# Layer 2 gather: evacuation of the projected edge features from PSUM moved from VectorE to ScalarE, through an SBUF staging buffer

A Trainium2 kernel in raw Bass, reviewed for correctness before it was run.

## The reference

~~~python
import numpy as np
import jax
import jax.numpy as jnp
def _softmax(x, axis=-1):
    return jax.nn.softmax(x, axis=axis)
def _gelu(x):
    return jax.nn.gelu(x, approximate=True)
def _silu(x):
    return jax.nn.silu(x)
def _sigmoid(x):
    return jax.nn.sigmoid(x)
def _layernorm(x, axis=-1, eps=1e-05):
    m = jnp.mean(x, axis=axis, keepdims=True)
    v = jnp.var(x, axis=axis, keepdims=True)
    return (x - m) / jnp.sqrt(v + eps)
def _scatter_add(tgt, idx, src, axis=0):
    return tgt.at[idx].add(src)
def _segment_sum(src, seg, n):
    return jax.ops.segment_sum(src, seg, n)
kernel_name = 'mk_gnn_preln_d4_gnn_r32_3f9e62'
def setup_inputs(seed: int=0):
    np.random.seed(seed)
    _w = jnp.asarray
    def _rec_inputs():
        import jax
        import jax.numpy as jnp
        _gk = jax.random.key(seed)
        x = -0.000202 + 1 * jax.random.normal(jax.random.fold_in(_gk, 1), (3125, 64), jnp.float32)
        _s = jax.random.randint(jax.random.fold_in(_gk, 2), (25000,), 0, 3125, jnp.int32)
        _d = jax.random.randint(jax.random.fold_in(_gk, 3), (25000,), 0, 3125, jnp.int32)
        _loop = jnp.arange(3125, dtype=jnp.int32)
        src = jnp.concatenate([_s, _d, _loop])
        dst = jnp.concatenate([_d, _s, _loop])
        _o = jnp.argsort(dst, stable=True)
        src = src[_o]
        dst = dst[_o]
        edge_attr_32 = -5.16925e-05 + 1.00005 * jax.random.normal(jax.random.fold_in(_gk, 13), (53125, 32), jnp.float32)
        edge_attr_64 = -8.16379e-05 + 0.999858 * jax.random.normal(jax.random.fold_in(_gk, 14), (53125, 64), jnp.float32)
        edge_weight = jax.random.uniform(jax.random.fold_in(_gk, 16), (53125,), jnp.float32, 0.0, 0.999999)
        edge_weight_n2 = jax.random.uniform(jax.random.fold_in(_gk, 17), (53125,), jnp.float32, 0.0, 0.999999)
        return (x, src, dst, edge_attr_32, edge_attr_64, edge_weight, edge_weight_n2)
    x, src, dst, edge_attr_32, edge_attr_64, edge_weight, edge_weight_n2 = _rec_inputs()
    def _L0_gnn_setup():
        import jax, jax.numpy as jnp
        import numpy as np
        N_NODES = 3125
        N_EDGES = 100000
        EDGE_OUT = 32
        HID = 128
        NODE_OUT = 64
        N_GRAPHS = 16
        key = jax.random.key(seed)
        ks = jax.random.split(key, 9)
        x = jax.random.normal(ks[0], (N_NODES, 64), dtype=jnp.float32)
        edge_index = jax.random.randint(ks[1], (2, N_EDGES), 0, N_NODES, dtype=jnp.int64)
        edge_attr = jax.random.normal(ks[2], (N_EDGES, EDGE_OUT), dtype=jnp.float32)
        u = jax.random.normal(ks[3], (N_GRAPHS, 1), dtype=jnp.float32)
        batch = jnp.sort(jax.random.randint(ks[4], (N_NODES,), 0, N_GRAPHS, dtype=jnp.int64))
        d_in = 3 * EDGE_OUT + 1
        W1 = jax.random.normal(ks[5], (d_in, HID), dtype=jnp.float32) / np.sqrt(d_in)
        b1 = jnp.zeros((HID,), dtype=jnp.float32)
        W2 = jax.random.normal(ks[6], (HID, NODE_OUT), dtype=jnp.float32) / np.sqrt(HID)
        b2 = jnp.zeros((NODE_OUT,), dtype=jnp.float32)
        return {'x': x, 'edge_index': edge_index, 'edge_attr': edge_attr, 'u': u, 'batch': batch, 'W1': W1, 'b1': b1, 'W2': W2, 'b2': b2}
    _L0_gnn_all = _L0_gnn_setup()
    _L0_gnn_in = {k: v for k, v in _L0_gnn_all.items() if k in ('u', 'W1', 'b1', 'W2', 'b2')}
    del _L0_gnn_all
    def _L1_gnn_setup():
        import jax, jax.numpy as jnp
        import numpy as np
        N, DIM, H, E = (50000, 64, 8, 25000)
        NEG_SLOPE = 0.2
        key = jax.random.key(seed)
        ks = jax.random.split(key, 6)
        x = jax.random.normal(ks[0], (N, DIM), dtype=jnp.float32)
        edge_index = jax.random.randint(ks[1], (2, E), 0, N, dtype=jnp.int32)
        W = jax.random.normal(ks[2], (DIM, H * DIM), dtype=jnp.float32) * (1.0 / np.sqrt(DIM))
        att_src = jax.random.normal(ks[3], (H, DIM), dtype=jnp.float32) * (1.0 / np.sqrt(DIM))
        att_dst = jax.random.normal(ks[4], (H, DIM), dtype=jnp.float32) * (1.0 / np.sqrt(DIM))
        bias = jnp.zeros((DIM,), dtype=jnp.float32)
        return {'x': x, 'edge_index': edge_index, 'W': W, 'att_src': att_src, 'att_dst': att_dst, 'bias': bias}
    _L1_gnn_all = _L1_gnn_setup()
    _L1_gnn_in = {k: v for k, v in _L1_gnn_all.items() if k in ('W', 'att_src', 'att_dst', 'bias')}
    del _L1_gnn_all
    def _L2_gnn_setup():
        import jax, jax.numpy as jnp
        import numpy as np
        N_NODES = 3125
        N_EDGES = 50000
        D = 64
        def _segment_mean(data, segment_ids, num_segments):
            num = jax.ops.segment_sum(data, segment_ids, num_segments=num_segments)
            den = jax.ops.segment_sum(jnp.ones_like(data), segment_ids, num_segments=num_segments)
            return num / (1e-06 + den)
        key = jax.random.key(seed)
        ks = jax.random.split(key, 10)
        s = 1.0 / np.sqrt(D)
        return {'node_emb': jax.random.normal(ks[0], (N_NODES, D), jnp.float32), 'edge_emb': jax.random.normal(ks[1], (N_EDGES, D), jnp.float32), 'W1_msg': jax.random.normal(ks[2], (3 * D, D), jnp.float32) * s, 'b1_msg': jnp.zeros((D,), jnp.float32), 'W2_msg': jax.random.normal(ks[3], (D, D), jnp.float32) * s, 'b2_msg': jnp.zeros((D,), jnp.float32), 'W1_upd': jax.random.normal(ks[4], (2 * D, D), jnp.float32) * s, 'b1_upd': jnp.zeros((D,), jnp.float32), 'W2_upd': jax.random.normal(ks[5], (D, D), jnp.float32) * s, 'b2_upd': jnp.zeros((D,), jnp.float32), 'senders': jax.random.randint(ks[6], (N_EDGES,), 0, N_NODES), 'receivers': jax.random.randint(ks[7], (N_EDGES,), 0, N_NODES)}
    _L2_gnn_all = _L2_gnn_setup()
    _L2_gnn_in = {k: v for k, v in _L2_gnn_all.items() if k in ('W1_msg', 'b1_msg', 'W2_msg', 'b2_msg', 'W1_upd', 'b1_upd', 'W2_upd', 'b2_upd')}
    del _L2_gnn_all
    def _L3_gnn_setup():
        import jax, jax.numpy as jnp
        import numpy as np
        N, E, D_IN, D_OUT = (2048, 32768, 64, 64)
        EPS = 1e-08
        key = jax.random.key(seed)
        ks = jax.random.split(key, 8)
        h = jax.random.normal(ks[0], (N, D_IN), dtype=jnp.float32)
        edge_index = jax.random.randint(ks[1], (2, E), 0, N, dtype=jnp.int64 if jax.config.jax_enable_x64 else jnp.int32)
        adj_v = jax.random.uniform(ks[2], (E,), dtype=jnp.float32)
        deg_v = jax.random.uniform(ks[3], (E,), dtype=jnp.float32)
        W = jax.random.normal(ks[4], (D_IN, D_OUT), dtype=jnp.float32) / np.sqrt(D_IN)
        b = jax.random.normal(ks[5], (D_OUT,), dtype=jnp.float32) * 0.01
        deg_coeff = jnp.array([0.5, 0.0], dtype=jnp.float32)
        coeff_param = jnp.zeros((3,), dtype=jnp.float32)
        scale_param = 2.0 * jnp.ones((1,), dtype=jnp.float32)
        return {'h': h, 'edge_index': edge_index, 'adj_v': adj_v, 'deg_v': deg_v, 'W': W, 'b': b, 'deg_coeff': deg_coeff, 'coeff_param': coeff_param, 'scale_param': scale_param}
    _L3_gnn_all = _L3_gnn_setup()
    _L3_gnn_in = {k: v for k, v in _L3_gnn_all.items() if k in ('W', 'b', 'deg_coeff', 'coeff_param', 'scale_param')}
    del _L3_gnn_all
    return {'x': x, 'src': src, 'dst': dst, 'edge_attr_32': edge_attr_32, 'edge_attr_64': edge_attr_64, 'edge_weight': edge_weight, 'edge_weight_n2': edge_weight_n2, 'L0_gnn_u': _L0_gnn_in['u'], 'L0_gnn_W1': _L0_gnn_in['W1'], 'L0_gnn_b1': _L0_gnn_in['b1'], 'L0_gnn_W2': _L0_gnn_in['W2'], 'L0_gnn_b2': _L0_gnn_in['b2'], 'L1_gnn_W': _L1_gnn_in['W'], 'L1_gnn_att_src': _L1_gnn_in['att_src'], 'L1_gnn_att_dst': _L1_gnn_in['att_dst'], 'L1_gnn_bias': _L1_gnn_in['bias'], 'L2_gnn_W1_msg': _L2_gnn_in['W1_msg'], 'L2_gnn_b1_msg': _L2_gnn_in['b1_msg'], 'L2_gnn_W2_msg': _L2_gnn_in['W2_msg'], 'L2_gnn_b2_msg': _L2_gnn_in['b2_msg'], 'L2_gnn_W1_upd': _L2_gnn_in['W1_upd'], 'L2_gnn_b1_upd': _L2_gnn_in['b1_upd'], 'L2_gnn_W2_upd': _L2_gnn_in['W2_upd'], 'L2_gnn_b2_upd': _L2_gnn_in['b2_upd'], 'L3_gnn_W': _L3_gnn_in['W'], 'L3_gnn_b': _L3_gnn_in['b'], 'L3_gnn_deg_coeff': _L3_gnn_in['deg_coeff'], 'L3_gnn_coeff_param': _L3_gnn_in['coeff_param'], 'L3_gnn_scale_param': _L3_gnn_in['scale_param']}
def reference(x, src, dst, edge_attr_32, edge_attr_64, edge_weight, edge_weight_n2, L0_gnn_u, L0_gnn_W1, L0_gnn_b1, L0_gnn_W2, L0_gnn_b2, L1_gnn_W, L1_gnn_att_src, L1_gnn_att_dst, L1_gnn_bias, L2_gnn_W1_msg, L2_gnn_b1_msg, L2_gnn_W2_msg, L2_gnn_b2_msg, L2_gnn_W1_upd, L2_gnn_b1_upd, L2_gnn_W2_upd, L2_gnn_b2_upd, L3_gnn_W, L3_gnn_b, L3_gnn_deg_coeff, L3_gnn_coeff_param, L3_gnn_scale_param):
    import jax
    import jax.numpy as jnp
    def _L0_gnn_ref(x, edge_index, edge_attr, u, batch, W1, b1, W2, b2):
        import jax, jax.numpy as jnp
        import numpy as np
        N_NODES = 3125
        N_EDGES = 100000
        EDGE_OUT = 32
        HID = 128
        NODE_OUT = 64
        N_GRAPHS = 16
        N = x.shape[0]
        row = edge_index[0]
        seg_sum = jax.ops.segment_sum(edge_attr, row, num_segments=N)
        seg_max = jax.ops.segment_max(edge_attr, row, num_segments=N)
        cnt = jax.ops.segment_sum(jnp.ones((edge_attr.shape[0], 1), edge_attr.dtype), row, num_segments=N)
        seg_mean = seg_sum / jnp.maximum(cnt, 1.0)
        seg_max = jnp.where(cnt > 0, seg_max, 0.0)
        h = jnp.concatenate([seg_sum, seg_max, seg_mean, u[batch]], axis=1)
        h = jax.nn.relu(h @ W1 + b1)
        return h @ W2 + b2
    def _L1_gnn_ref(x, edge_index, W, att_src, att_dst, bias):
        import jax, jax.numpy as jnp
        import numpy as np
        N, DIM, H, E = (50000, 64, 8, 25000)
        NEG_SLOPE = 0.2
        n = x.shape[0]
        loops = jnp.arange(n, dtype=edge_index.dtype)
        src = jnp.concatenate([edge_index[0], loops])
        dst = jnp.concatenate([edge_index[1], loops])
        h = (x @ W).reshape(n, H, DIM)
        a_src = jnp.einsum('nhc,hc->nh', h, att_src)
        a_dst = jnp.einsum('nhc,hc->nh', h, att_dst)
        logits = jax.nn.leaky_relu(a_src[src] + a_dst[dst], negative_slope=NEG_SLOPE)
        seg_max = jax.ops.segment_max(logits, dst, num_segments=n)
        seg_max = jnp.where(jnp.isfinite(seg_max), seg_max, 0.0)
        e = jnp.exp(logits - seg_max[dst])
        denom = jax.ops.segment_sum(e, dst, num_segments=n)
        alpha = e / denom[dst]
        msg = h[src] * alpha[:, :, None]
        out = jax.ops.segment_sum(msg, dst, num_segments=n)
        return out.mean(axis=1) + bias
    def _L2_gnn_ref(node_emb, edge_emb, W1_msg, b1_msg, W2_msg, b2_msg, W1_upd, b1_upd, W2_upd, b2_upd, senders, receivers):
        import jax, jax.numpy as jnp
        import numpy as np
        N_NODES = 3125
        N_EDGES = 50000
        D = 64
        def _segment_mean(data, segment_ids, num_segments):
            num = jax.ops.segment_sum(data, segment_ids, num_segments=num_segments)
            den = jax.ops.segment_sum(jnp.ones_like(data), segment_ids, num_segments=num_segments)
            return num / (1e-06 + den)
        sender_emb = node_emb[senders]
        receiver_emb = node_emb[receivers]
        msg_in = jnp.concatenate([edge_emb, sender_emb, receiver_emb], axis=-1)
        h = jax.nn.silu(msg_in @ W1_msg + b1_msg)
        edge_messages = h @ W2_msg + b2_msg
        node_messages = _segment_mean(edge_messages, receivers, node_emb.shape[0])
        upd_in = jnp.concatenate([node_emb, node_messages], axis=-1)
        hu = jax.nn.silu(upd_in @ W1_upd + b1_upd)
        new_node_emb = hu @ W2_upd + b2_upd
        return new_node_emb
    def _L3_gnn_ref(h, edge_index, adj_v, deg_v, W, b, deg_coeff, coeff_param, scale_param):
        import jax, jax.numpy as jnp
        import numpy as np
        N, E, D_IN, D_OUT = (2048, 32768, 64, 64)
        EPS = 1e-08
        n_nodes = h.shape[0]
        Wh = h @ W + b
        row, col = (edge_index[0], edge_index[1])
        sc = jax.nn.softplus(deg_coeff[0] * deg_v + deg_coeff[1])
        Wr = Wh[row]
        Wc = Wh[col]
        dot = jnp.sum(Wr * Wc, axis=-1)
        nr = jnp.sqrt(jnp.sum(Wr * Wr, axis=-1))
        nc = jnp.sqrt(jnp.sum(Wc * Wc, axis=-1))
        sim = dot / jnp.maximum(nr * nc, EPS)
        sim_pos = jax.nn.relu(sim)
        sim_neg = -jax.nn.relu(-sim)
        no_diag = (row != col).astype(Wh.dtype)
        base = adj_v * sc * no_diag
        prop_pos = jax.ops.segment_sum((base * sim_pos)[:, None] * Wc, row, num_segments=n_nodes)
        prop_neg = jax.ops.segment_sum((base * sim_neg)[:, None] * Wc, row, num_segments=n_nodes)
        coeff = jax.nn.softmax(coeff_param)
        scale = jax.nn.softplus(scale_param)
        return scale * (coeff[0] * prop_pos + coeff[1] * prop_neg + coeff[2] * Wh)
    edge_index = jnp.stack([src, dst])
    batch0 = jnp.zeros((3125,), jnp.int32)
    h = jnp.maximum(_layernorm(x, axis=-1), 0.0)
    x = x + _L0_gnn_ref(h, edge_index, edge_attr_32, L0_gnn_u, batch0, L0_gnn_W1, L0_gnn_b1, L0_gnn_W2, L0_gnn_b2)
    h = jnp.maximum(_layernorm(x, axis=-1), 0.0)
    x = x + _L1_gnn_ref(h, edge_index, L1_gnn_W, L1_gnn_att_src, L1_gnn_att_dst, L1_gnn_bias)
    h = jnp.maximum(_layernorm(x, axis=-1), 0.0)
    x = x + _L2_gnn_ref(h, edge_attr_64, L2_gnn_W1_msg, L2_gnn_b1_msg, L2_gnn_W2_msg, L2_gnn_b2_msg, L2_gnn_W1_upd, L2_gnn_b1_upd, L2_gnn_W2_upd, L2_gnn_b2_upd, src, dst)
    h = jnp.maximum(_layernorm(x, axis=-1), 0.0)
    x = x + _L3_gnn_ref(h, edge_index, edge_weight, edge_weight_n2, L3_gnn_W, L3_gnn_b, L3_gnn_deg_coeff, L3_gnn_coeff_param, L3_gnn_scale_param)
    return x
_drawn_inputs = setup_inputs
def setup_inputs(seed=0):
    import zlib
    import numpy as np
    out = dict(_drawn_inputs(seed))
    spreads = {'L0_gnn_b1': (0.0, 0.1),
     'L0_gnn_b2': (0.0, 0.1),
     'L1_gnn_bias': (0.0, 0.1),
     'L2_gnn_b1_msg': (0.0, 0.573),
     'L2_gnn_b2_msg': (0.0, 0.322),
     'L2_gnn_b1_upd': (0.0, 0.1),
     'L2_gnn_b2_upd': (0.0, 0.1),
     'L3_gnn_coeff_param': (0.0, 0.1)}
    factors = {'edge_weight_n2': 2.797,
     'L1_gnn_att_src': 6.726,
     'L1_gnn_att_dst': 44.54,
     'L3_gnn_b': 3.973,
     'L0_gnn_u': 2.817}
    for name, (base, spread) in spreads.items():
        noise = np.random.default_rng([zlib.crc32(name.encode()), seed]).standard_normal(out[name].shape)
        drawn = base * np.exp(spread * noise) if base else spread * noise
        out[name] = jnp.asarray(drawn.astype(out[name].dtype))
    for name, factor in factors.items():
        out[name] = (out[name] * factor).astype(out[name].dtype)
    return out
~~~

## The kernel before

This version passed the check below.

Parts that the change does not touch are left out, as marked.

~~~python
import concourse.bass as bass
from concourse import mybir
from contextlib import ExitStack
F32 = mybir.dt.float32
BF16 = mybir.dt.bfloat16
I32 = mybir.dt.int32
ALU = mybir.AluOpType
ACT = mybir.ActivationFunctionType
AX = mybir.AxisListType
P = 128
N = 3125
E = 53125
NT = 25
NP = NT * P
M = N + E
J = 440
L = P * J
SORT_W = 512
SORT_L = P * SORT_W
CP = L // SORT_W
TB = 44
NBLK = J // TB
RING = 2
BIG = 3.4028235e38
KEY_ONE = 1 << 28
D = 64
H = 8
WIN = 16
NWIN = 196
ACC_W = 200
IB = 14
BODIES = 46
ITEMS = IB * BODIES
R0 = 36
RE = 66
# ... lines 36 to 57 left out
def build(nc, a, out):
    top = ExitStack()
    with top:
        K = Kern()
        K.nc, K.a, K.out = nc, a, out
        K.semaphores = []
        def sb(n, s, d=F32):
            return top.enter_context(nc.sbuf_tensor(n, s, d))
        def dram(n, s, d=F32):
            return nc.dram_tensor(n, s, d, kind="Internal").ap()
# ... lines 68 to 103 left out
        with Phase(K, "ep") as ph:
            ring = Ring(ph, RE, I32)
            with nc.sbuf_tensor("F", [CP, H, SORT_W], F32) as K.F, \
                    nc.sbuf_tensor("item_rel", [P, ITEMS], F32) as K.item_rel, \
                    nc.sbuf_tensor("sel", [P, 4, ITEMS], F32) as K.sel:
                with nc.sbuf_tensor("atp", [P, J, 2 * H], F32) as K.atp:
# ... lines 110 to 112 left out
                with nc.sbuf_tensor("acc", [P, ACC_W, D + 1], F32) as K.acc:
                    with nc.sbuf_tensor("item_ex", [P, H, ITEMS], F32) as K.item_ex:
# ... lines 115 to 121 left out
        with nc.sbuf_tensor("wh", [P, NT, R3], F32) as K.wh:
# ... lines 123 to 128 left out
class Step:
# ... lines 130 to 133 left out
    def __exit__(self, kind, *rest):
        if kind is None and self.meet:
            ET = mybir.EngineType
# ... lines 137 to 150 left out
class Phase:
# ... lines 152 to 158 left out
    def sb(self, n, s, d=F32):
        return self.st.enter_context(self.nc.sbuf_tensor(f"{self.name}_{n}", s, d))
    def ps(self, n, s=(P, 512), d=F32):
        return self.st.enter_context(self.nc.psum_tensor(f"{self.name}_{n}", list(s), d))
    def sem(self, n):
        s = self.nc.alloc_semaphore(name=f"{self.name}_{n}")
        self.K.semaphores.append(s)
        return s
    def sems(self, *names):
        return [self.sem(n) for n in names]
def sort_keys(K, name, nodes, key, first=False, pairs=False, alone=False):
    nc = K.nc
    W = SORT_W
    with Phase(K, "sort" + name) as ph:
        raw = ph.sb("raw", [P, W], I32)
        other = ph.sb("other", [P, 2, W], I32) if pairs else None
        X = [ph.sb("x0", [P, W]), ph.sb("x1", [P, W])]
# ... lines 176 to 184 left out
        with Step(nc, pool_ahead=not first) as block:
            @block.gpsimd
            def _(pool):
                if first:
# ... lines 189 to 192 left out
                    nc.gpsimd.affine_select(out=K.ident[:, :], in_=K.ident[:, :], compare_op=ALU.not_equal, fill=1.0,
                                            base=0, pattern=[[-1, P]], channel_multiplier=1)
                    nc.gpsimd.iota(K.pcol[:, :], [[1, 1]], base=0, channel_multiplier=1).then_inc(consts, 1)
                    nc.gpsimd.iota(K.iot[:, :], [[1, NP]], base=0, channel_multiplier=0, allow_small_or_imprecise_dtypes=True)
                    nc.gpsimd.memset(K.lower[:, :], 0.0).then_inc(cleared, 1)
# ... lines 198 to 201 left out
            def _(dve):
# ... lines 203 to 209 left out
                if first:
                    dve.wait_ge(consts, 1)
                dve.wait_ge(loaded, 48 if pairs else 16)
                for b in range(7):
                    did(nc.vector.tensor_scalar(bits[:, b:b + 1], K.pcol[:, :], b, 1, ALU.logical_shift_right, ALU.bitwise_and))
# ... lines 215 to 228 left out
                for k in range(1, 17):
# ... lines 230 to 240 left out
                    for b in range(k - 1, -1, -1):
                        if k >= 10 and b in (k - 1, 8):
                            swaps.append((cur, spare, n))
                            if alone:
                                dve.wait_ge(turned, len(swaps))
                                did(nc.vector.tensor_copy(spare[:, :], turn_ps[(len(swaps) - 1) % 2][:, :]))
                                settle()
# ... lines 248 to 260 left out
            def _(pe):
                if first:
                    pe.wait_ge(consts, 1)
                for m, (c, t, at) in enumerate(swaps):
                    pe.wait_ge(step, at)
                    for g in range(4):
                        last = nc.tensor.transpose(turn_ps[m % 2][:, g * P:(g + 1) * P], c[:, g * P:(g + 1) * P], K.ident[:, :])
                    last.then_inc(turned, 1)
            @block.scalar
            def _(act):
                for m, (c, t, at) in enumerate(() if alone else swaps):
                    act.wait_ge(turned, m + 1)
                    nc.scalar.copy(t[:, :], turn_ps[m % 2][:, :]).then_inc(swapped, 1)
            @block.sync
            def _(sp):
# ... lines 276 to 284 left out
                sp.dma_start(key.rearrange("(p f) -> p f", p=P), raw[:, :]).then_inc(stored, 16)
                sp.wait_ge(stored, 48 if first else 16)
def list_setup(K, by):
    nc = K.nc
    HI, LO = 50, 64
# ... lines 290 to 433 left out
def gather_rounds(nc, pool, ring, table, idx, freed, taken=None):
# ... lines 435 to 456 left out
    rounds(pool, body, NBLK // ring.size)
def seg_masks(v, keep, js, kb, mb=None, nb=None, mk=None):
    v.tensor_copy(kb[:, :], keep[:, js])
    v.drain()
# ... lines 461 to 616 left out
def node_dense(K, name, feat, F, w1, hid, func, b1, w2, put, w1d=None, pool_ahead=False):
# ... lines 618 to 620 left out
    with Phase(K, name) as ph:
# ... lines 622 to 631 left out
        C = D if two else hid
        with Step(nc, pool_ahead) as block:
# ... lines 634 to 644 left out
            def _(pe):
                for t in range(n_groups + 2):
                    if t < n_groups:
                        w, n = groups[t]
                        if t >= 2:
                            pe.wait_ge(moved, t - 1)
                        for k in range(n):
                            last = nc.tensor.transpose(pa[t % 2][0:F, k * P:(k + 1) * P], feat[:, w + k, :], K.ident[:, :])
                        last.then_inc(turned, 1)
                    if t == 1 and nl:
                        pe.wait_ge(loaded, 16 * nl)
                    if 1 <= t <= n_groups:
                        u = t - 1
                        n = groups[u][1]
                        pe.wait_ge(moved, u + 1)
                        if two:
                            if u >= 2:
# ... lines 662 to 680 left out
            def _(act):
                for t in range(n_groups + 1):
                    if t < n_groups:
                        n = groups[t][1]
                        act.wait_ge(turned, t + 1)
                        if t >= 2:
                            act.wait_ge(first if two else second, t - 1)
                        nc.scalar.copy(ft[:, t % 2, 0:n * P], pa[t % 2][0:F, 0:n * P]).then_inc(moved, 1)
                    if two and t == 1:
                        act.wait_ge(loaded, 16 * nl)
# ... lines 691 to 698 left out
            def _(dve):
                for t, (w, n) in enumerate(groups):
                    dve.wait_ge(second, t + 1)
                    put(nc.vector, slice(w, w + n), pc[t % 2][:, 0:n * C].rearrange("p (w c) -> p w c", c=C)).then_inc(used, 1)
def normalise(K, name, pool_ahead=False):
    nc = K.nc
# ... lines 705 to 736 left out
def layer0_finish(K):
# ... lines 738 to 771 left out
    with Phase(K, "t1") as ph:
        W = ph.sb("W", [D, H, D])
        at = ph.sb("at", [D, 2, H, D])
        V = ph.sb("V", [D, 2 * H])
# ... lines 776 to 778 left out
        with Step(nc, True) as block:
            @block.sync
            def _(sp):
                sp.dma_start(W[:, :, :], K.a["L1_gnn_W"].rearrange("k (h c) -> k h c", h=H)).then_inc(loaded, 16)
                for i, n in enumerate(("L1_gnn_att_src", "L1_gnn_att_dst")):
                    sp.dma_start(at[:, i], K.a[n].unsqueeze(0).to_broadcast([D, H, D])).then_inc(loaded, 16)
            @block.vector
            def _(dve):
# ... lines 787 to 809 left out
def edge_gathers(K, ph, ring):
# ... lines 811 to 813 left out
    with Step(nc, meet=False) as block:
        @block.gpsimd
        def _(pool):
# ... lines 817 to 819 left out
            def gather(it, s, first):
                nc.gpsimd.tensor_copy(ring.idx[:, s, :], K.by_dst.ent[:, block_cols(it, s)]).then_inc(ring.indexed, 1)
                pool.wait_ge(ring.indexed, it * RING + s + 1)
                if not first:
                    pool.wait_ge(stored[s], it * 16)
                pool.sem_inc(ring.begun, 1)
# ... lines 826 to 842 left out
def src_to_tiles(K):
    nc = K.nc
    with Phase(K, "s2t") as ph:
# ... lines 846 to 851 left out
        turn = ph.ps("turn")
        loaded, ready, turned = ph.sems("loaded", "ready", "turned")
        with Step(nc, True) as block:
            @block.sync
# ... lines 856 to 860 left out
            def _(dve):
# ... lines 862 to 877 left out
                v.tensor_tensor(K.nmc[:, 1:2], K.nxc[:, :], same[:, :], ALU.mult)
                dve.wait_ge(turned, 1)
                v.tensor_copy(K.srct[:, :].rearrange("q (p g) -> q g p", g=4),
                              turn[:, :].rearrange("q (g p) -> q g p", g=4)[:, :, 0:CP])
            @block.tensor
            def _(pe):
                pe.wait_ge(ready, 1)
                for g in range(4):
                    last = nc.tensor.transpose(turn[:, g * P:g * P + CP], srcf[:, g * P:(g + 1) * P], K.ident[0:CP, 0:CP])
                last.then_inc(turned, 1)
def layer1_gather(K):
    nc = K.nc
    with Phase(K, "l1g") as ph:
# ... lines 891 to 893 left out
        with Step(nc, True, meet=False) as block:
# ... lines 895 to 898 left out
            def _(act):
                def body(it, first):
                    for s in range(RING):
                        act.wait_ge(ring.gathered[s], (it + 1) * TB * 16)
                        act.dma_start(K.g1[:, block_cols(it, s), :], ring.rows[:, s, :, 0:D + 1]).then_inc(stored[s], 16)
                        nc.scalar.copy(K.atp[:, block_cols(it, s), :], ring.rows[:, s, :, D + 1:D + 17]).then_inc(kept[s], 1)
                rounds(act, body)
                for s in range(RING):
# ... lines 907 to 924 left out
def layer1_softmax(K):
    nc = K.nc
    W = SORT_W
    with Phase(K, "l1s") as ph:
        A = ph.sb("A", [CP, 2 * H, W])
        F = K.F
# ... lines 931 to 941 left out
        small = ph.ps("small")
        turned, moved, got, made, crossed, ready, expd, begin, begun = ph.sems(
            "turned", "moved", "got", "made", "crossed", "ready", "expd", "begin", "begun")
        with Step(nc, True) as block:
            @block.gpsimd
# ... lines 947 to 952 left out
            def _(pe):
                for r in range(2 * H):
                    if r >= 4:
                        pe.wait_ge(moved, r - 3)
                    for g in range(4):
                        lt = nc.tensor.transpose(bank[r % 4][0:CP, g * P:(g + 1) * P], K.atp[:, g::4, r], K.ident[:, :])
                    lt.then_inc(turned, 1)
                pe.wait_ge(made, 1)
                for i in range(2):
# ... lines 962 to 970 left out
            def _(act):
                for r in range(2 * H):
                    act.wait_ge(turned, r + 1)
                    nc.scalar.copy(A[:, r, :], bank[r % 4][0:CP, :]).then_inc(moved, 1)
                for h in range(H):
                    act.wait_ge(ready, h + 1)
                    nc.scalar.activation(F[:, h, :], F[:, h, :], ACT.Exp).then_inc(expd, 1)
            @block.vector
            def _(dve):
# ... lines 980 to 989 left out
                v.tensor_scalar(mr[:, W - 1:], mr[:, W - 1:], BIG, None, ALU.mult)
                dve.wait_ge(moved, 2 * H)
                dve.wait_ge(got, 16)
                v.tensor_tensor(A[:, H:, :], A[:, H:, :], mk[:, :].unsqueeze(1).to_broadcast([CP, H, W]), ALU.mult)
# ... lines 994 to 998 left out
                v.drain()
                v.scalar_tensor_tensor(A[:, 0:H, :], A[:, 0:H, :], 0.2, A[:, 0:H, :], ALU.mult, ALU.max)
                v.drain()
                for h in range(H):
                    v.tensor_tensor_scan(F[:, h, :], mb[:, :], A[:, h, :], -BIG, ALU.min, ALU.max)
                v.drain()
                v.tensor_copy(last[:, :], F[:, :, W - 1])
# ... lines 1006 to 1011 left out
                v.drain()
                v.tensor_tensor_scan(tot[:, :], nmt[:, 0, :], small[0:H, 2 * P:2 * P + CP], -BIG, ALU.min, ALU.max)
                v.memset(shf[:, 0:1], -BIG)
                v.drain()
# ... lines 1016 to 1020 left out
                for h in range(H):
                    v.tensor_tensor_scan(A[:, H + h, :], mb[:, :], A[:, h, :], ini[:, 0, h:h + 1], ALU.min, ALU.max)
                v.drain()
                for h in range(H):
                    v.tensor_tensor_scan(F[:, h, ::-1], mr[:, ::-1], A[:, H + h, ::-1], -BIG, ALU.min, ALU.max)
                v.drain()
                v.tensor_copy(last[:, :], F[:, :, 0])
                v.drain().then_inc(made, 1)
                dve.wait_ge(crossed, 3)
                v.tensor_tensor_scan(tot[:, ::-1], nmt[:, 1, ::-1], small[0:H, 2 * P:2 * P + CP][:, ::-1], -BIG, ALU.min, ALU.max)
                v.memset(shf[:, CP - 1:], -BIG)
                v.drain()
# ... lines 1033 to 1037 left out
                for h in range(H):
                    v.tensor_tensor_scan(F[:, h, ::-1], mr[:, ::-1], A[:, H + h, ::-1], ini[:, 1, h:h + 1], ALU.min, ALU.max)
                v.drain()
                for h in range(H):
                    v.tensor_tensor(F[:, h, :], A[:, h, :], F[:, h, :], ALU.subtract).then_inc(ready, 1)
def layer1_items(K):
    nc = K.nc
    HI = ITEMS // 2
    with Phase(K, "l1i") as ph:
# ... lines 1047 to 1058 left out
        bank = [ph.ps(f"bank{i}") for i in range(2)]
        far, loaded, compared, counted, selected, spread = ph.sems(
            "far", "loaded", "compared", "counted", "selected", "spread")
        with Step(nc, True) as block:
# ... lines 1063 to 1070 left out
            def _(dve):
# ... lines 1072 to 1115 left out
                for i in range(2):
                    dve.wait_ge(spread, i + 1)
                    hs = slice(i * HI, (i + 1) * HI)
                    v.scalar_tensor_tensor(K.item_rel[:, hs], wa[:, hs], -float(WIN), bank[i][:, 0:HI], ALU.mult, ALU.add)
            @block.tensor
# ... lines 1121 to 1132 left out
def layer1_spread(K):
    nc = K.nc
    HI = ITEMS // 2
    with Phase(K, "l1x") as ph:
        bank = [ph.ps(f"bank{i}") for i in range(4)]
        spread, kept = ph.sems("spread", "kept")
        with Step(nc, True) as block:
            @block.vector
# ... lines 1141 to 1154 left out
            def _(act):
                for n in range(2 * H):
                    h, i = n // 2, n % 2
                    act.wait_ge(spread, n + 1)
                    nc.scalar.copy(K.item_ex[:, h, i * HI:(i + 1) * HI], bank[n % 4][:, 0:HI]).then_inc(kept, 1)
def layer1_sums(K):
    nc = K.nc
    with Phase(K, "l1a") as ph:
# ... lines 1163 to 1166 left out
        fetched = [ph.sem(f"fetched{b}") for b in range(2)]
        weighed, multiplied, added, settled = ph.sems("weighed", "multiplied", "added", "settled")
        part = lambda b, u: pa[b][u // 7][:, u % 7 * (D + 1):(u % 7 + 1) * (D + 1)]
        with Step(nc, True) as block:
            @block.sync
            def _(sp):
                def body(it, first):
                    for b in range(2):
                        n = it * 2 + b
                        t, = values(nc, K.item_first[0:1, bass.ds(n, 1)], mybir.EngineType.SP, J - IB)
                        if not first:
                            sp.wait_ge(multiplied, n - 1)
                        sp.dma_start(g[:, b], K.g1[:, bass.ds(t, IB), :]).then_inc(fetched[b], 16)
                rounds(sp, body, BODIES // 2)
            @block.tensor
            def _(pe):
                def body(it, first):
                    for b in range(2):
# ... lines 1185 to 1187 left out
                        pe.wait_ge(fetched[b], (it + 1) * 16)
                        if not first:
                            pe.wait_ge(added, n - 1)
                        for u in range(IB):
# ... lines 1192 to 1224 left out
def layer1_finish(K):
    nc = K.nc
    with Phase(K, "l1f") as ph:
        rec = ph.sb("rec", [P, ACC_W])
        bias = ph.sb("bias", [P, D])
        W = ph.sb("W", [D, H * D])
        nrm = ph.sb("nrm", [P, 2, H, D])
        at = ph.sb("at", [D, 2, H, 8, WIN])
        pt = [[ph.ps(f"pt{i}{j}") for j in range(2)] for i in range(2)]
        po = [ph.ps(f"po{i}") for i in range(2)]
        loaded, scaled, turned, moved, times, added = ph.sems("loaded", "scaled", "turned", "moved", "times", "added")
        with Step(nc, True) as block:
            @block.sync
# ... lines 1238 to 1242 left out
            def _(dve):
                v = nc.vector
                dve.wait_ge(loaded, 32)
                v.tensor_scalar(rec[:, :], K.acc[:, :, D], 1e-30, None, ALU.max)
                v.tensor_tensor(K.x[:, :, :], K.x[:, :, :], bias[:, :].unsqueeze(1).to_broadcast([P, NT, D]), ALU.add)
                v.drain()
                v.reciprocal(rec[:, :], rec[:, :])
                v.drain()
                for w in range(NT + 1):
                    if w < NT:
                        if w >= 2:
                            dve.wait_ge(turned, w - 1)
                        v.tensor_tensor(nrm[:, w % 2], K.acc[:, 8 * w:8 * w + 8, 0:D],
                                        rec[:, 8 * w:8 * w + 8].unsqueeze(2).to_broadcast([P, 8, D]), ALU.mult).then_inc(scaled, 1)
                    if w >= 1:
                        u = w - 1
                        dve.wait_ge(times, u + 1)
                        v.scalar_tensor_tensor(K.x[:, u, :], po[u % 2][:, 0:D], 1.0 / H, K.x[:, u, :], ALU.mult, ALU.add).then_inc(added, 1)
            @block.tensor
            def _(pe):
                pe.wait_ge(loaded, 32)
                for w in range(NT + 1):
                    if w < NT:
                        pe.wait_ge(scaled, w + 1)
                        if w >= 2:
                            pe.wait_ge(moved, 2 * (w - 1))
                        for m in range(8):
                            lt = nc.tensor.transpose(pt[w % 2][m // 4][0:D, m % 4 * P:(m % 4 + 1) * P], nrm[:, w % 2, m, :], K.ident[:, :])
                        lt.then_inc(turned, 1)
                    if w >= 1:
                        u = w - 1
                        pe.wait_ge(moved, 2 * (u + 1))
                        if u >= 2:
                            pe.wait_ge(added, u - 1)
                        for h in range(H):
                            lt = nc.tensor.matmul(po[u % 2][:, 0:D],
                                                  at[:, u % 2, h].rearrange("c m s -> c (m s)"),
                                                  W[:, h * D:(h + 1) * D], start=(h == 0), stop=(h == H - 1))
                        lt.then_inc(times, 1)
            @block.scalar
            def _(act):
                for w in range(NT):
                    act.wait_ge(turned, w + 1)
                    if w >= 2:
                        act.wait_ge(times, w - 1)
                    for i in range(2):
                        nc.scalar.copy(at[:, w % 2, :, 4 * i:4 * i + 4, :],
                                       pt[w % 2][i][0:D, :].rearrange("c (m h s) -> c h m s", m=4, h=H)).then_inc(moved, 1)
def layer2_tables(K):
    nc = K.nc
    normalise(K, "n2", True)
    with Phase(K, "t2") as ph:
        W = ph.sb("W", [D, R2])
# ... lines 1296 to 1311 left out
def layer3_weights(K, scratch):
    nc = K.nc
    with Phase(K, "w3") as ph:
        dstf, y, z = (scratch[:, i, :] for i in range(3))
        co = K.co_parts
        loaded, d1, d2, a1, a2 = ph.sems("loaded", "d1", "d2", "a1", "a2")
        with Step(nc, meet=False) as block:
            @block.sync
# ... lines 1320 to 1326 left out
            def _(dve):
# ... lines 1328 to 1332 left out
                v.tensor_copy(co[:, 7:8], co[:, 6:7])
                v.tensor_reduce(co[:, 3:4], co[:, 0:3], AX.X, ALU.max)
                v.drain()
                v.tensor_scalar(z, y, -1.0, None, ALU.mult)
                v.tensor_scalar(K.co[:, 4:5], co[:, 7:8], -1.0, None, ALU.mult)
                v.tensor_scalar(co[:, 0:3], co[:, 0:3], co[:, 3:4], None, ALU.subtract)
                v.drain()
                v.tensor_tensor(z, z, y, ALU.min)
                v.tensor_tensor(K.co[:, 4:5], K.co[:, 4:5], co[:, 7:8], ALU.min)
                v.drain().then_inc(d1, 1)
                dve.wait_ge(a1, 3)
                v.tensor_scalar(z, z, 1.0, None, ALU.add)
                v.tensor_scalar(K.co[:, 4:5], K.co[:, 4:5], 1.0, None, ALU.add)
                v.tensor_reduce(co[:, 3:4], co[:, 0:3], AX.X, ALU.add)
                v.drain().then_inc(d2, 1)
                v.reciprocal(co[:, 3:4], co[:, 3:4])
                v.tensor_scalar(y, y, 0.0, None, ALU.max)
                v.tensor_scalar(co[:, 7:8], co[:, 7:8], 0.0, None, ALU.max)
                v.tensor_tensor(dstf, dstf, K.nodes[:, :], ALU.not_equal)
                v.drain()
                v.tensor_scalar(K.co[:, 0:3], co[:, 0:3], co[:, 3:4], None, ALU.mult)
                v.tensor_tensor(dstf, dstf, meta[:, :, 0], ALU.mult)
                dve.wait_ge(a2, 2)
                v.tensor_tensor(y, y, z, ALU.add)
                v.tensor_tensor(K.co[:, 3:4], co[:, 7:8], K.co[:, 4:5], ALU.add)
                v.drain()
                v.tensor_tensor(K.base[:, :], dstf, y, ALU.mult)
            @block.scalar
            def _(act):
                act.wait_ge(d1, 1)
                nc.scalar.activation(z, z, ACT.Exp).then_inc(a1, 1)
                nc.scalar.activation(K.co[:, 4:5], K.co[:, 4:5], ACT.Exp).then_inc(a1, 1)
                nc.scalar.activation(co[:, 0:3], co[:, 0:3], ACT.Exp).then_inc(a1, 1)
                act.wait_ge(d2, 1)
                nc.scalar.activation(z, z, ACT.Ln).then_inc(a2, 1)
                nc.scalar.activation(K.co[:, 4:5], K.co[:, 4:5], ACT.Ln).then_inc(a2, 1)
def layer2_gather(K):
    nc = K.nc
    GRP = 4
    G = TB // GRP
    with Phase(K, "l2g") as ph:
        scratch = ph.sb("scratch", [P, 3, J])
        layer3_weights(K, scratch)
        ring = Ring(ph, R2)
        u = ph.sb("u", [P, RING, TB, RE], I32)
        wm = ph.sb("wm", [D, D])
        at = ph.sb("at", [D, 2, GRP * P])
        pt = [ph.ps(f"pt{i}") for i in range(2)]
        pu = [ph.ps(f"pu{i}") for i in range(2)]
        loaded, turned, moved, times, summed = ph.sems("loaded", "turned", "moved", "times", "summed")
        sums = ph.sb("sums", [P, RING, TB, D])
        first = ph.sb("first", [P, R2])
        q = ph.sb("q", [P, D])
        kb = ph.sb("kb", [P, TB])
        mk = ph.sb("mk", [P, TB])
        got = ph.sem("got")
        fetched, mixed, acted, scanned, freed, stored = (
            [ph.sem(f"{n}{s}") for s in range(RING)] for n in ("fetched", "mixed", "acted", "scanned", "freed", "stored"))
        turned_all = [ph.sem(f"turned_all{s}") for s in range(RING)]
        out = K.sums2.rearrange("(p j) d -> p j d", p=P)
        with Step(nc) as block:
            @block.gpsimd
            def _(pool):
                nc.gpsimd.indirect_dma_start(out=first[:, :], out_offset=None, in_=K.tab2,
                                             in_offset=bass.IndirectOffsetOnAxis(ap=K.by_dst.node0[:, 0:1], axis=0)).then_inc(got, 16)
                gather_rounds(nc, pool, ring, K.tab2, None, [(freed, 1)], taken=(fetched, u))
            @block.sync
            def _(sp):
                sp.dma_start(wm[:, :], K.a["L2_gnn_W1_msg"][0:D, :]).then_inc(loaded, 16)
                def body(it, isfirst):
                    for s in range(RING):
                        if not isfirst:
                            sp.wait_ge(turned_all[s], it)
                            sp.wait_ge(ring.gathered[s], it * TB * 16)
                        sp.dma_start(u[:, s], K.rowsd[:, block_cols(it, s), :]).then_inc(fetched[s], 16)
                        if not isfirst:
                            sp.wait_ge(scanned[s], it)
                            sp.dma_start(out[:, block_cols(it - 1, s), :], sums[:, s]).then_inc(stored[s], 16)
                rounds(sp, body)
                for s in range(RING):
                    sp.wait_ge(scanned[s], NBLK // RING)
                    sp.dma_start(out[:, block_cols(NBLK // RING - 1, s), :], sums[:, s]).then_inc(stored[s], 16)
                for s in range(RING):
                    sp.wait_ge(stored[s], NBLK // RING * 16)
            @block.tensor
            def _(pe):
                pe.wait_ge(loaded, 16)
                def body(it, first):
                    for s in range(RING):
                        pe.wait_ge(fetched[s], (it + 1) * 16)
                        r = u[:, s].bitcast(F32)
                        base = (it * RING + s) * G
                        for g in range(G + 1):
                            if g < G:
                                if not first or s or g >= 2:
                                    pe.wait_ge(moved, base + max(g - 1, 0))
                                for k in range(GRP):
                                    last = nc.tensor.transpose(pt[g % 2][0:RE, k * P:(k + 1) * P], r[:, GRP * g + k, :], K.ident[:, :])
                                last.then_inc(turned_all[s] if g == G - 1 else turned, 1)
                            if g >= 1:
                                n = g - 1
                                pe.wait_ge(moved, base + n + 1)
                                if not first or s or n >= 2:
                                    pe.wait_ge(summed, base + max(n - 1, 0))
                                for k in range(GRP):
                                    last = nc.tensor.matmul(pu[n % 2][:, k * D:(k + 1) * D],
                                                            at[:, n % 2, k * P:(k + 1) * P], wm[:, :], start=True, stop=True)
                                last.then_inc(times, 1)
                rounds(pe, body)
            @block.scalar
            def _(act):
                def body(it, isfirst):
                    for s in range(RING):
                        base = (it * RING + s) * G
                        for g in range(G):
                            if g < G - 1:
                                act.wait_ge(turned, (it * RING + s) * (G - 1) + g + 1)
                            else:
                                act.wait_ge(turned_all[s], it + 1)
                            if not isfirst or s or g >= 2:
                                act.wait_ge(times, base + max(g - 1, 0))
                            nc.scalar.copy(at[:, g % 2, :], pt[g % 2][0:D, :]).then_inc(moved, 1)
                        act.wait_ge(mixed[s], it + 1)
                        nc.scalar.activation(sums[:, s], sums[:, s], ACT.Silu).then_inc(acted[s], 1)
                rounds(act, body)
            @block.vector
            def _(dve):
                v = nc.vector
                v.memset(K.st[:, :], 0.0)
                dve.wait_ge(got, 16)
                v.tensor_copy(q[:, :], first[:, D:])
                def body(it, isfirst):
                    for s in range(RING):
                        r = ring.rows
                        seg_masks(v, K.by_dst.keep, block_cols(it, s), kb, mk=mk)
                        dve.wait_ge(ring.gathered[s], (it + 1) * TB * 16)
                        v.tensor_tensor(r[:, s, :, D:], r[:, s, :, D:], mk[:, :].unsqueeze(2).to_broadcast([P, TB, D]), ALU.mult)
                        for g in range(G):
                            dve.wait_ge(times, (it * RING + s) * G + g + 1)
                            js = slice(GRP * g, GRP * (g + 1))
                            v.tensor_tensor(r[:, s, js, 0:D], r[:, s, js, 0:D], pu[g % 2][:, 0:GRP * D].rearrange("p (t d) -> p t d", d=D),
                                            ALU.add).then_inc(summed, 1)
                        v.drain()
                        for f in range(D):
                            v.tensor_tensor_scan(r[:, s, :, D + f], kb[:, :], r[:, s, :, D + f], q[:, f:f + 1], ALU.mult, ALU.add)
                        v.drain()
                        if not isfirst:
                            dve.wait_ge(stored[s], it * 16)
                        v.tensor_tensor(sums[:, s], r[:, s, :, 0:D], r[:, s, :, D:], ALU.add)
                        v.tensor_copy(q[:, :], r[:, s, TB - 1, D:])
                        v.drain().then_inc(mixed[s], 1)
                        dve.wait_ge(acted[s], it + 1)
                        v.tensor_tensor(sums[:, s], sums[:, s], kb[:, :].unsqueeze(2).to_broadcast([P, TB, D]), ALU.mult).then_inc(freed[s], 1)
                        v.drain()
                        for f in range(D):
                            v.tensor_tensor_scan(sums[:, s, :, f], kb[:, :], sums[:, s, :, f], K.st[:, f:f + 1], ALU.mult, ALU.add)
                        v.drain().then_inc(scanned[s], 1)
                        v.tensor_copy(K.st[:, :], sums[:, s, TB - 1, :])
                rounds(dve, body)
def layer2_finish(K):
    nc = K.nc
    with Phase(K, "l2f") as ph:
        res = ph.sb("res", [P, NT, D])
        feat = ph.sb("feat", [P, NT, 2 * D])
        b2m = ph.sb("b2m", [P, D])
        b2u = ph.sb("b2u", [P, D])
        W2m = ph.sb("W2m", [D, D])
        r = ph.sb("r", [P, 2, NT])
        loaded = ph.sem("loaded")
        collect(K, K.by_dst, K.sums2, D, res)
        with Step(nc) as block:
            @block.sync
            def _(sp):
                for t, n in ((b2m, "L2_gnn_b2_msg"), (b2u, "L2_gnn_b2_upd")):
                    sp.dma_start(t[:, :], K.a[n].unsqueeze(0).to_broadcast([P, D])).then_inc(loaded, 16)
                sp.dma_start(W2m[:, :], K.a["L2_gnn_W2_msg"]).then_inc(loaded, 16)
                sp.wait_ge(loaded, 48)
            @block.vector
            def _(dve):
                v = nc.vector
                wide = lambda t, n: t.unsqueeze(2).to_broadcast([P, NT, n])
                row = lambda t: t[:, :].unsqueeze(1).to_broadcast([P, NT, D])
                dve.wait_ge(loaded, 48)
                v.tensor_scalar(r[:, 0], K.by_dst.cnt[:, :], 1e-6, None, ALU.add)
                v.tensor_scalar(r[:, 1], K.by_dst.cnt[:, :], 0.0, None, ALU.is_gt)
                v.tensor_tensor(K.x[:, :, :], K.x[:, :, :], row(b2u), ALU.add)
                v.tensor_copy(feat[:, :, 0:D], K.hn[:, :, :])
# ... lines 1520 to 1531 left out
def layer3_gather(K):
# ... lines 1533 to 1535 left out
    with Phase(K, "t3") as ph:
        b = ph.sb("b", [P, D])
        W = ph.sb("W", [D, D])
        sq = ph.sb("sq", [P, NT, D])
        loaded, d1, a3 = ph.sems("loaded", "d1", "a3")
        with Step(nc) as block:
            @block.sync
# ... lines 1543 to 1564 left out
    with Phase(K, "l3g") as ph:
# ... lines 1566 to 1580 left out
        with Step(nc) as block:
# ... lines 1582 to 1587 left out
            def _(sp):
                def body(it, isfirst):
                    for s in range(RING):
                        if not isfirst:
                            sp.wait_ge(scanned[s], it)
                            sp.dma_start(out[:, block_cols(it - 1, s), :], sums[:, s]).then_inc(stored[s], 16)
# ... lines 1594 to 1600 left out
            def _(dve):
# ... lines 1602 to 1604 left out
                v.tensor_copy(q[:, :], first[:, 0:C1])
                def body(it, isfirst):
                    for s in range(RING):
                        r = ring.rows
# ... lines 1609 to 1619 left out
                        v.tensor_reduce(dot[:, :], prod[:, :, :], AX.X, ALU.add)
                        v.tensor_scalar(nn[:, :], nn[:, :], 1e-8, None, ALU.max)
                        v.drain()
                        v.reciprocal(nn[:, :], nn[:, :])
# ... lines 1624 to 1626 left out
                        v.tensor_scalar(neg[:, :], dot[:, :], 0.0, K.co[:, 1:2], ALU.min, ALU.mult)
                        v.tensor_scalar(nn[:, :], dot[:, :], 0.0, K.co[:, 0:1], ALU.max, ALU.mult)
                        v.drain()
                        v.tensor_tensor(dot[:, :], nn[:, :], neg[:, :], ALU.add)
                        v.tensor_copy(bb[:, :], K.base[:, block_cols(it, s)])
                        v.drain()
                        v.tensor_tensor(dot[:, :], dot[:, :], bb[:, :], ALU.mult)
                        v.drain()
                        if not isfirst:
                            dve.wait_ge(stored[s], it * 16)
                        v.tensor_tensor(sums[:, s], r[:, s, :, 0:D], dot[:, :].unsqueeze(2).to_broadcast([P, TB, D]), ALU.mult).then_inc(freed[s], 1)
# ... lines 1638 to 1643 left out
def layer3_finish(K):
    nc = K.nc
    with Phase(K, "l3f") as ph:
        res = ph.sb("res", [P, NT, D])
        has = ph.sb("has", [P, NT])
        done, stored = ph.sems("done", "stored")
        collect(K, K.by_src, K.sums3, D, res)
        with Step(nc) as block:
# ... lines 1652 to 1668 left out
def kernel(**inputs):
# ... lines 1670 to 1677 left out
    rest = np.full(SORT_L - L, 4095, i32)
    arrays = {k: v for k, v in i.items() if k[0] == "L" or k == "x"}
    arrays["nodess"] = np.concatenate([ids, i["src"], pad, rest])
    arrays["srcs"] = np.concatenate([ids, i["src"], pad, rest])
# ... lines 1682 to 1693 left out
    a = {k: nc.dram_tensor("in_" + k, v.shape, mybir.dt.from_np(v.dtype), kind="ExternalInput").ap()
         for k, v in arrays.items()}
    out = nc.dram_tensor("out_0", (N, D), F32, kind="ExternalOutput").ap()
# ... lines 1697 to 1700 left out
~~~

## The change

In `layer2_gather`, VectorE adds the PE projection of the edge attributes to the gathered rows in eleven small steps per block, each reading PSUM and each waiting on PE. The change lets ScalarE, which already evacuates the transposes, also copy each projected group from `pu` into a new SBUF buffer `proj` with one slot per ring slot. VectorE then makes one wide SBUF add per block. PE's reuse of the `pu` banks is paced by a new semaphore `projected`, which replaces `summed`.

~~~diff
--- before.py
+++ after.py
@@ -1376,11 +1376,12 @@
         ring = Ring(ph, R2)
         u = ph.sb("u", [P, RING, TB, RE], I32)
         wm = ph.sb("wm", [D, D])
         at = ph.sb("at", [D, 2, GRP * P])
+        proj = ph.sb("proj", [P, RING, TB, D])
         pt = [ph.ps(f"pt{i}") for i in range(2)]
         pu = [ph.ps(f"pu{i}") for i in range(2)]
-        loaded, turned, moved, times, summed = ph.sems("loaded", "turned", "moved", "times", "summed")
+        loaded, turned, moved, times, projected = ph.sems("loaded", "turned", "moved", "times", "projected")
         sums = ph.sb("sums", [P, RING, TB, D])
         first = ph.sb("first", [P, R2])
         q = ph.sb("q", [P, D])
         kb = ph.sb("kb", [P, TB])
@@ -1432,9 +1433,9 @@
                             if g >= 1:
                                 n = g - 1
                                 pe.wait_ge(moved, base + n + 1)
                                 if not first or s or n >= 2:
-                                    pe.wait_ge(summed, base + max(n - 1, 0))
+                                    pe.wait_ge(projected, base + max(n - 1, 0))
                                 for k in range(GRP):
                                     last = nc.tensor.matmul(pu[n % 2][:, k * D:(k + 1) * D],
                                                             at[:, n % 2, k * P:(k + 1) * P], wm[:, :], start=True, stop=True)
                                 last.then_inc(times, 1)
@@ -1443,16 +1444,24 @@
             def _(act):
                 def body(it, isfirst):
                     for s in range(RING):
                         base = (it * RING + s) * G
-                        for g in range(G):
-                            if g < G - 1:
-                                act.wait_ge(turned, (it * RING + s) * (G - 1) + g + 1)
-                            else:
-                                act.wait_ge(turned_all[s], it + 1)
-                            if not isfirst or s or g >= 2:
-                                act.wait_ge(times, base + max(g - 1, 0))
-                            nc.scalar.copy(at[:, g % 2, :], pt[g % 2][0:D, :]).then_inc(moved, 1)
+                        for g in range(G + 1):
+                            if g < G:
+                                if g < G - 1:
+                                    act.wait_ge(turned, (it * RING + s) * (G - 1) + g + 1)
+                                else:
+                                    act.wait_ge(turned_all[s], it + 1)
+                                if not isfirst or s or g >= 2:
+                                    act.wait_ge(times, base + max(g - 1, 0))
+                                nc.scalar.copy(at[:, g % 2, :], pt[g % 2][0:D, :]).then_inc(moved, 1)
+                            if g == 1 and not isfirst:
+                                act.wait_ge(mixed[s], it)
+                            if g >= 1:
+                                n = g - 1
+                                act.wait_ge(times, base + g)
+                                nc.scalar.copy(proj[:, s, GRP * n:GRP * g, :],
+                                               pu[n % 2][:, 0:GRP * D].rearrange("p (t d) -> p t d", d=D)).then_inc(projected, 1)
                         act.wait_ge(mixed[s], it + 1)
                         nc.scalar.activation(sums[:, s], sums[:, s], ACT.Silu).then_inc(acted[s], 1)
                 rounds(act, body)
             @block.vector
@@ -1466,13 +1475,10 @@
                         r = ring.rows
                         seg_masks(v, K.by_dst.keep, block_cols(it, s), kb, mk=mk)
                         dve.wait_ge(ring.gathered[s], (it + 1) * TB * 16)
                         v.tensor_tensor(r[:, s, :, D:], r[:, s, :, D:], mk[:, :].unsqueeze(2).to_broadcast([P, TB, D]), ALU.mult)
-                        for g in range(G):
-                            dve.wait_ge(times, (it * RING + s) * G + g + 1)
-                            js = slice(GRP * g, GRP * (g + 1))
-                            v.tensor_tensor(r[:, s, js, 0:D], r[:, s, js, 0:D], pu[g % 2][:, 0:GRP * D].rearrange("p (t d) -> p t d", d=D),
-                                            ALU.add).then_inc(summed, 1)
+                        dve.wait_ge(projected, (it * RING + s + 1) * G)
+                        v.tensor_tensor(r[:, s, :, 0:D], r[:, s, :, 0:D], proj[:, s], ALU.add)
                         v.drain()
                         for f in range(D):
                             v.tensor_tensor_scan(r[:, s, :, D + f], kb[:, :], r[:, s, :, D + f], q[:, f:f + 1], ALU.mult, ALU.add)
                         v.drain()
~~~

## The check

The check is the build for the chip, then a run in the instruction-level simulator with its race detector on. The run must end, and the outputs must be finite and agree with the reference within bounds. The ways it can end:

A. it passes
B. a data race: two accesses to the same memory (SBUF, PSUM or DRAM) that nothing orders, a PSUM bank conflict among them
C. a semaphore race: a wait that different increments can meet, or an increment or clear that is not ordered with a wait and can change what the wait sees
D. deadlock or hang: instructions wait on each other for ever, whether the build finds the cycle, the simulator stops, or the run times out
E. NaN or inf turns up in an output or on the way
F. wrong values: finite, but they differ from the reference by more than the check allows
G. a read of memory that was never written or still holds another tile's data, or an access out of bounds
H. the build refuses the kernel: no space, an operand or instruction that the hardware rules do not allow, or a check of the builder such as low-precision accumulation
I. the chip stops the program with an error

## The review, before the run

Sizes: `RING` = 2, `TB` = 44, `G` = 11, `NBLK` = 10, so there are five rounds of two blocks and `base = (it*2+s)*11`.

**`pu` banks (PE writes, ScalarE reads).**
- RAW: ScalarE's `act.wait_ge(times, base + g)` covers matmul group n = g-1, because `times` is base+n+1 after that group.
- WAR: PE waits `projected >= base + max(n-1, 0)`. For n ≥ 2 that means groups 0..n-2 of this block are copied, so the last user of `pu[n % 2]` is done.
- `G` is odd, so group 10 uses `pu[0]` and so does the next block's group 0. That group waits for `projected >= base`, the whole previous block. Group 1 waits for the same value.
- The first block's groups 0 and 1 need no wait.
- ScalarE reads one bank while PE writes the other, and VectorE no longer touches PSUM here. No collision.

**`pt` and `at`.** The waits on `moved`, `turned`, `turned_all` and `times` keep their values. `moved` is still incremented eleven times per block.

**`proj` (ScalarE writes, VectorE reads).**
- RAW: `dve.wait_ge(projected, (it * RING + s + 1) * G)` needs 11, 22, … 110. ScalarE is the only incrementer, eleven per block. Slices `GRP*n:GRP*g` for n = 0..10 cover all 44 columns, so nothing unwritten is read.
- WAR: slot s is rewritten one round later. ScalarE waits `mixed[s] >= it` at g == 1, before the first `proj` copy. VectorE raises `mixed[s]` on a drain after the add. ScalarE has also already passed `mixed[s] >= it+1` in the previous round, so the wait is redundant but harmless.

**Deadlock.** This place deserves the least trust, since ScalarE now has two roles in PE's loop.
- At step g, ScalarE copies `at` (`moved` = base+g+1), then waits for matmul g-1. PE's step g transposes group g, needing `moved >= base+g-1` (at g = 0 `moved >= base`). It then runs matmul g-1, needing `moved >= base+g` and at most `projected >= base+g-2` (at g = 1 `projected >= base`). Earlier ScalarE steps have already supplied these.
- First block with numbers: `moved` reaches 2, PE has waited only for 1, `times` becomes 1, and `projected` becomes 1. At g = 3, matmul 2 needs `moved >= 3` and `projected >= 1`, both met.
- Tail: at g = 11 there is no transpose on either side. PE needs `moved >= base+11`, then ScalarE needs `times >= base+11`.
- Across blocks: ScalarE waits for `mixed` of block b only after all of its projections, so VectorE can reach `mixed`. VectorE then waits for `acted` of the same block. Block b+1 needs nothing that comes after itself.
- SP's next `u` load depends on `turned_all`, the gathers and earlier `scanned` values. None wait on a later projection.

**Semaphores.** `projected` has one incrementing engine and a maximum of 110. Every `summed` use is replaced, and the semaphore count is unchanged. The register expressions have forms already used in this function.

**VectorE hazards.** The add writes columns 0:D of `r` while the preceding mask multiply writes D:. The existing drain follows both before the scan and the sum. `freed` still follows the last use of the ring rows.

**Shapes and numerics.** The ScalarE copy is `[128, 4, 64]` on both sides. The add is `[128, 44, 64]`, both inputs start at partition 0, and all are fp32. The copy adds no rounding and the operands of each addition are unchanged.

**Space.** `proj` adds 22,528 bytes per partition. The phase's visible buffers come to about 124 KB: ring rows 45,056, `u` 23,232, `sums` 22,528, `proj` 22,528, `scratch` 5,280, `at` 4,096, plus small ones. The Trainium skill's SBUF page gives about 208 KiB usable. The layer 1 phase already holds about 125 KB (`acc`, `F`, `item_ex`, `sel`, `item_rel` and its ring) plus local buffers beside the persistent tensors, so this should fit. The persistent list is not visible, which leaves a small doubt. PSUM use is unchanged.

Chances: A 90%, B 3%, C 1%, D 2%, E 0.5%, F 1%, G 0.5%, H 2%, I 0%.

Forecast: A

## The result

The version passed the check.

## Which parts matter

Each of these was run through the same check:

- the change without its part at lines 1447 to 1454 (from `for g in range(G):`) of the kernel before: deadlocked ("DeadlockException: Deadlock detected! / simulate(): machine quiescent with 30 timeline(s) still parked — deadlock: /   core 0 I-10081: parked on SemWait { wait: SyncWait { sync_type: semaphore, id: 110, ant_name: Some("l2g_turned"), wait_mode: sem_ge_imm, wait_value: Some(5), wait_reg: None }, receive_overhead_ns: 4 }")

## Why

The change holds because every wait on `projected` is backed by exactly one increment per group, and ScalarE makes those increments early enough for PE.

**Who releases `pu`.** PE waits before matmul group n with `pe.wait_ge(projected, base + max(n - 1, 0))`. The only increment is on ScalarE's copy out of `pu`, which ends in `.then_inc(projected, 1)`. For n ≥ 2 the wait means that groups up to n-2 are copied, so the bank `pu[n % 2]` is free. Group 10 of one block and group 0 of the next both use `pu[0]`. There the wait asks for `base`, which is the whole earlier block.

**The run with the ScalarE part left out.** Lines 1447 to 1454 then keep the old loop, and nothing increments `projected`.
- In the first block PE's step 3 transposes group 3, which brings `turned` to 4. It then reaches matmul n = 2, which needs `projected >= 1`. The transposes of group 4 stand after this wait in PE's code.
- ScalarE copies groups 0 to 3, since `times` has reached 2, and then waits at g = 4 for `turned` of 0 + 4 + 1 = 5.
- The tool quotes exactly this wait: `l2g_turned` with `wait_value: Some(5)`. ScalarE waits for PE, and PE waits for an increment that no code supplies.

PE's own wait is worked out from the code; the tool text shown names one of the 30 parked timelines.

**Why the full version does not stop.** At step g ScalarE copies group g into `at` and then waits with `act.wait_ge(times, base + g)`. PE's matmul g-1 needs `moved >= base + g`, given at step g-1, and `projected >= base + g - 2` for g ≥ 3, given at step g-2. Both lie earlier in ScalarE's order.

The loop must run to `G + 1`. With `range(G)` only ten groups per block would be copied. VectorE would wait for 11 in the first block while ScalarE waited for `mixed[0]` (not run).

**`proj` between ScalarE and VectorE.** VectorE waits with `dve.wait_ge(projected, (it * RING + s + 1) * G)`, so all eleven slices, 44 columns, are written before the wide add. A target one lower would let the add run beside the last copy, which is a race on `proj` (not run).

Reuse is ordered by `mixed[s]`, raised by a drain after the add. ScalarE has already waited for `mixed[s] >= it` at the end of slot s's block in the previous round, so the added `act.wait_ge(mixed[s], it)` repeats an order that exists. Written with `it + 1`, it would wait for an event that needs this block's own projections, and the kernel would stop (not run).

**PSUM reads.** `act.wait_ge(times, base + g)` orders the copy after matmul g-1. Without it ScalarE could read a bank that PE is writing (not run).

**Values.** The copy is fp32 to fp32, and each sum has the same two operands as before.

**What is not settled.** Only the ScalarE part was left out in a run. The PE and VectorE parts, and the extra `mixed` wait, have no run of their own. Nothing shown tells whether the change is faster. The pass shows that `proj` fits, but not how much space is left.

## On a chip

A simulator pass leaves open whether moving this work to ScalarE saves time, since no timing is shown. That PE and ScalarE stay apart on each `pu` bank rests on the semaphore waits in the code; by the Trainium skill's PSUM page an overlap on one bank and quadrant raises a collision error, with which the run still goes to its end, and reads can return wrong data, near the edge of the overlap even without the error. No chip run is shown.

## The review in hindsight

The forecast was right. The deciding step was the count of ScalarE's two roles against PE's loop: "PE's step g transposes group g", then matmul g-1 with "at most `projected >= base+g-2`", which "Earlier ScalarE steps have already supplied".

It also picked the right place to distrust. Its line "At g = 3, matmul 2 needs `moved >= 3` and `projected >= 1`, both met" names PE's first wait on `projected`. By count, that is where PE stops in the run with the ScalarE part left out.

The call that the extra `mixed` wait is "redundant but harmless" follows from the code, but no run tested the version without it. The space estimate was left with a small doubt because the persistent tensors are not visible, and the pass closes it.

## What to carry to other kernels

When the evacuation of a PSUM buffer moves to another engine, find the engine that now makes the release increments and check that it makes one per group, including the last group of a lagged loop. If that engine already feeds the producer, write both engines' steps side by side and check that the step of the other engine that meets each wait does not itself need anything that comes after that wait. A changed wait and its new increment belong together: here the wait without the increments stopped the kernel, by the count above at PE's first reuse of a `pu` bank.
